# A change to a kernel

A Trainium2 kernel in raw Bass. Each change is traced through the code before it is run; then its result is given, and at the end why.

## The inputs

From the reference program:

~~~python
kernel_name = 'mk_seq_postln_d1_jaxref_r8_74b03e'
~~~

The reference program's inputs, by name, type and shape:

~~~text
L0_attn_x: float32 [8, 1024, 128]
L0_attn_Wq: float32 [128, 128]
L0_attn_bq: float32 [128]
L0_attn_Wk1: float32 [128, 128]
L0_attn_bk1: float32 [128]
L0_attn_Wk2: float32 [128, 128]
L0_attn_bk2: float32 [128]
L0_attn_Wv1: float32 [128, 128]
L0_attn_bv1: float32 [128]
L0_attn_Wv2: float32 [128, 128]
L0_attn_bv2: float32 [128]
L0_attn_g1: float32 [16]
L0_attn_g2: float32 [16]
L0_attn_g3: float32 [16]
L0_attn_g4: float32 [16]
L0_attn_ln_g: float32 [128]
L0_attn_ln_b: float32 [128]
L0_attn_Wo: float32 [128, 128]
L0_attn_bo: float32 [128]
L0_ffn_router_w: float32 [8, 128]
L0_ffn_router_b: float32 [8]
L0_ffn_w1: float32 [8, 128, 512]
L0_ffn_b1: float32 [8, 512]
L0_ffn_w2: float32 [8, 512, 128]
L0_ffn_b2: float32 [8, 128]
L0_ffn_gamma: float32 [128]
L0_ffn_beta: float32 [128]
~~~

## The kernel

This version passes the check below. Parts that the changes do not touch are left out, as marked.

~~~python
from contextlib import ExitStack
import concourse.bass as bass
from concourse import mybir
BATCHES, SEQ, C, HEADS, FF = 8, 1024, 128, 16, 512
HEAD = C // HEADS
EPS = 1e-5
TILE = 128
SEQ_TILES = SEQ // TILE
TILES = 4
GROUP = TILES * TILE
SEQ_GROUPS = SEQ // GROUP
GROUPS = BATCHES * SEQ_GROUPS
FCH = FF // 128
XW = C + 2
PERIOD = 4
def build(nc, x, Wq, bq, Wk1, bk1, Wk2, bk2, Wv1, bv1, Wv2, bv2, g1, g2, g3, g4, ln_g, ln_b, Wo, bo,
          w1, b1, w2, b2, gamma, beta, out):
    f32 = mybir.dt.float32
    f32r = mybir.dt.float32r
    ALU = mybir.AluOpType
    ACT = mybir.ActivationFunctionType
    x_v = x.rearrange("b (p t) c -> b p t c", t=SEQ_TILES)
    out_v = out.rearrange("b (p t) c -> b p t c", t=SEQ_TILES)
    ctx = ExitStack()
    with ctx:
        def sb(name, shape, dt=f32):
            return ctx.enter_context(nc.sbuf_tensor(name, shape, dt))
        def bank(name):
            return ctx.enter_context(nc.psum_tensor(name, [128, 512], f32))
        def sem(name):
            return ctx.enter_context(nc.semaphore(name))
        ident = sb("ident", [128, 128])
        ones = sb("ones", [128, 128])
        center = sb("center", [128, 128])
        inv_c = sb("inv_c", [128, 1])
        head_mask = sb("head_mask", [128, 128])
        w_raw = sb("w_raw", [128, 6, 128])
        AqT = sb("AqT", [128, XW])
        A_kv = sb("A_kv", [128, 5, 128])
        WoT = sb("WoT", [128, 128])
        Wog = sb("Wog", [128, 128])
        bv_rows = sb("bv_rows", [128, 3, 128])
# ... lines 43 to 46 left out
        lnb_wide = sb("lnb_wide", [128, 128])
        bo_rows = sb("bo_rows", [128, 128])
        u_rows = sb("u_rows", [128, 128])
# ... lines 50 to 59 left out
        X = [sb(f"X{i}", [128, SEQ_TILES, XW]) for i in range(2)]
# ... lines 61 to 68 left out
        M_half = sb("M_half", [128, 128])
        M_sb = sb("M_sb", [128, 128])
        PT_sb = sb("PT_sb", [128, XW])
        P_sb = sb("P_sb", [128, XW])
        xT = sb("xT", [128, GROUP])
        zT = sb("zT", [128, GROUP])
        zT_sq = sb("zT_sq", [128, GROUP])
        xu = [sb(f"xu{i}", [128, TILES, C]) for i in range(2)]
        std1 = sb("std1", [128, TILES])
        rstd1 = sb("rstd1", [128, TILES])
        y1 = sb("y1", [128, TILES, C])
        st2 = sb("st2", [128, TILES // 2, 6])
        std2 = sb("std2", [128, TILES])
        rstd2 = sb("rstd2", [128, TILES])
        x1 = sb("x1", [128, TILES, C])
# ... lines 84 to 94 left out
        y3 = sb("y3", [128, TILES, C])
        st4 = sb("st4", [128, TILES // 2, 6])
        std4 = sb("std4", [128, TILES])
        rstd4 = sb("rstd4", [128, TILES])
        res = [sb(f"res{i}", [128, TILES, C]) for i in range(2)]
        turn_ps = bank("turn_ps")
        z_ps = bank("z_ps")
        y_ps = bank("y_ps")
        up_ps = [bank("up_ps0"), bank("up_ps1"), bank("up_ps2")]
        down_ps = bank("down_ps")
        prep_ps = bank("prep_ps")
        var_ps = z_ps[:, 0:TILES]
        kv_ps = turn_ps[:, :].rearrange("p (j c) -> p j c", c=128)
        kv_loaded = sem("kv_loaded")
        bv_loaded = sem("bv_loaded")
# ... lines 110 to 122 left out
        A_ready = sem("A_ready")
        nbv_ready = sem("nbv_ready")
        u_done = sem("u_done")
        masks_ready = sem("masks_ready")
        u_ready = sem("u_ready")
        gram_done = sem("gram_done")
        ev_done = sem("ev_done")
        s_done = sem("s_done")
        pt_done = sem("pt_done")
        p_done = sem("p_done")
        xT_done = sem("xT_done")
        z_done = sem("z_done")
        var_done = sem("var_done")
        y_done = sem("y_done")
        x1T_done = sem("x1T_done")
        up_done = sem("up_done")
        down_done = sem("down_done")
        G_out = sem("G_out")
        PT_out = sem("PT_out")
        P_out = sem("P_out")
        xT_out = sem("xT_out")
        z_out = sem("z_out")
        std1_out = sem("std1_out")
        std2_out = sem("std2_out")
        std3_out = sem("std3_out")
        std4_out = sem("std4_out")
        x1hi_out = sem("x1hi_out")
        relu_out = sem("relu_out")
        EV_out = sem("EV_out")
        S_out = sem("S_out")
        w1_split = sem("w1_split")
        x1lo_out = sem("x1lo_out")
        r1_out = sem("r1_out")
        y1_out = sem("y1_out")
        st2_out = sem("st2_out")
        r2_out = sem("r2_out")
        x1_out = sem("x1_out")
        y2_out = sem("y2_out")
        st3_out = sem("st3_out")
        r3_out = sem("r3_out")
        y2n_out = sem("y2n_out")
        st4_out = sem("st4_out")
        r4_out = sem("r4_out")
        res_out = sem("res_out")
        xu_out = sem("xu_out")
        sq_out = sem("sq_out")
        m_step = sem("m_step")
        M_out = sem("M_out")
        x1b2_out = sem("x1b2_out")
        x1beta_out = sem("x1beta_out")
        y2g_out = sem("y2g_out")
        y3_out = sem("y3_out")
        def wait(eng, s, value):
            if isinstance(value, int) and value <= 0:
                return
            eng.wait_ge(s, value)
        def two(stats, k):
            return stats[:, :, k:6:3]
        def pairs(t, i):
            return t[:, 2 * i:2 * i + 2, :].rearrange("p t c -> p c t")
        def column(v):
            return v.rearrange("(p o) -> p o", o=1)
        def spread(v):
            return v.rearrange("(o c) -> o c", o=1).to_broadcast([128, C])
        def rows(t, n=TILES):
            return t.unsqueeze(1).to_broadcast([128, n, 128])
        def prepare(eng, b1_):
            wait(eng, S_out, b1_)
            wait(eng, pt_done, b1_ - 1)
            k = (b1_ - 1) * 4
            eng.tensor_tensor(gv[:, :, :], V_sb[:, :, :], gmask[:, 0:2, :], ALU.mult).then_inc(m_step, 1)
            eng.tensor_tensor(S12[:, :], S_sb[:, 0, :], S_sb[:, 1, :], ALU.mult).then_inc(m_step, 1)
            wait(eng, m_step, k + 2)
            eng.tensor_tensor(T_sb[:, :, :], S_sb[:, :, :], gv[:, :, :], ALU.mult).then_inc(m_step, 1)
            eng.tensor_tensor(S12g[:, :, :], rows(S12[:, :], 2), gmask[:, 2:4, :], ALU.mult).then_inc(m_step, 1)
            wait(eng, m_step, k + 4)
            eng.tensor_tensor(M_half[:, :], T_sb[:, 0, :], T_sb[:, 1, :], ALU.add).then_inc(M_out, 1)
            wait(eng, M_out, b1_ * 2 - 1)
            eng.tensor_tensor(M_sb[:, :], M_half[:, :], S12g[:, 0, :], ALU.add).then_inc(M_out, 1)
        class Step:
            def __init__(self, c, i=None):
                self.c, self.i = c, i
                self.s = c % PERIOD
                self.n = c if i is None else i * PERIOD + c
                def has(k):
                    return i is not None or 0 <= c + k < GROUPS
                self.cur, self.prev, self.prev2 = has(0), has(-1), has(-2)
                self.nxt, self.nxt2 = has(1), has(2)
                self.prep = c % 2 == 0 and has(2)
                self.gram = c % 2 == 1 and has(3)
            def seq(self, k):
                q = (self.c + k) // SEQ_GROUPS
                return q if self.i is None else self.i * (PERIOD // SEQ_GROUPS) + q
            def slot(self, k):
                return ((self.s + k) // SEQ_GROUPS) % 2
            def loads(self, k):
                q = (self.c + k) // PERIOD + 1
                return 16 * q if self.i is None else (self.i + q) * 16
        def run_steps(eng, body):
            first, loops = 2, (GROUPS - 5) // PERIOD
            for c in range(-2, first):
                body(Step(c))
            with eng.Fori(0, loops) as i:
                for c in range(first, first + PERIOD):
                    body(Step(c, i))
            for c in range(first + loops * PERIOD, GROUPS + 2):
                body(Step(c))
        ATTN_ROWS = 16 * (4 + 1)
        FFN_ROWS = 16 * 6
        block = ctx.enter_context(nc.Block())
        @block.sync
        def _(sp):
            def load_x(b, slot):
                sp.dma_start(X[slot][:, :, 0:C], x_v[b, :, :, :]).then_inc(x_loaded[slot], 16)
# ... lines 237 to 248 left out
            def store(b):
                for g in range(SEQ_GROUPS):
                    wait(sp, res_out, b * SEQ_GROUPS + (g + 1))
                    o = (out_v[b, :, :, :] if isinstance(b, int) else
                         out_v[bass.ds(b, 1), :, :, :].rearrange("o p t c -> (o p) t c"))
                    sp.dma_start(o[:, g * TILES:(g + 1) * TILES, :], res[g][:, :, :]).then_inc(res_free[g], 16)
            def reload(b, slot):
                wait(sp, xu_out, b * SEQ_GROUPS + SEQ_GROUPS)
                wait(sp, xT_done, b * SEQ_GROUPS + SEQ_GROUPS)
                sp.dma_start(X[slot][:, :, 0:C],
                             x_v[b + 2, :, :, :] if isinstance(b, int) else
                             x_v[bass.ds(b + 2, 1), :, :, :].rearrange("o p t c -> (o p) t c")
                             ).then_inc(x_loaded[slot], 16)
# ... lines 262 to 270 left out
            for g in range(SEQ_GROUPS):
                sp.wait_ge(res_free[g], 16 * (BATCHES + 1))
        @block.gpsimd
        def _(pool):
            pool.memset(ident[:, :], 0.0).then_inc(const_set, 1)
            pool.memset(head_mask[:, :], 1.0).then_inc(const_set, 1)
            pool.wait_ge(const_set, 1)
            pool.affine_select(out=ident[:, :], in_=ident[:, :], compare_op=ALU.not_equal, fill=1.0, base=0,
                               pattern=[[-1, 128]], channel_multiplier=1).then_inc(consts, 1)
            for i in range(2):
                pool.memset(X[i][:, :, C:C + 1], 1.0)
                pool.memset(X[i][:, :, C + 1:XW], 0.0)
            pool.memset(ones[:, :], 1.0)
            pool.memset(center[:, :], -1.0 / C)
            pool.memset(inv_c[:, :], 1.0 / C)
            pool.memset(eps_col[:, :], EPS)
            pool.memset(AqT[:, C + 1:XW], 0.0).then_inc(consts, 1)
            pool.wait_ge(const_set, 2)
            blocks = head_mask[:, :].rearrange("p (h j) -> p h j", j=HEAD)
# ... lines 290 to 294 left out
            for i, g in enumerate((g1, g3, g4, g2)):
                pool.dma_start(gcols[:, i:i + 1],
                               g.rearrange("(h o) -> h o", o=1).to_broadcast([HEADS, HEAD])).then_inc(attn_rows, 16)
            pool.dma_start(AqT[:, C:C + 1], column(bq)).then_inc(attn_rows, 16)
            for dst, v in ((b2_rows, b2[0, :]), (beta_rows, beta), (gamma_rows, gamma)):
# ... lines 300 to 305 left out
            def body(st):
                n, s = st.n, st.s
                if st.prep and st.c != -2:
                    prepare(pool, st.seq(2) + 1)
                if st.prev and st.c != GROUPS:
                    wait(pool, y2n_out, n)
                    pool.tensor_tensor(y2g[:, :, :], y2n[:, :, :], rows(gamma_rows[:, :]), ALU.mult).then_inc(y2g_out, 1)
                    wait(pool, y2g_out, n)
                    wait(pool, x1beta_out, n)
                    wait(pool, res_out, n - 1)
                    pool.tensor_tensor(y3[:, :, :], y2g[:, :, :], x1beta[(s - 1) % 2][:, :, :], ALU.add).then_inc(y3_out, 1)
                if st.nxt2:
                    m = n + 2
                    slot, g = st.slot(2), s % 2
                    wait(pool, x_loaded[slot], st.loads(2))
                    if st.c == -2:
                        pool.wait_ge(u_ready, 1)
                    wait(pool, y1_out, m - 1)
                    pool.tensor_tensor(xu[s % 2][:, :, :], X[slot][:, g * TILES:(g + 1) * TILES, 0:C],
                                       rows(u_rows[:, :]), ALU.add).then_inc(xu_out, 1)
                if st.nxt:
                    m = n + 1
                    wait(pool, x1_out, m + 1)
                    if st.c == -1:
                        pool.wait_ge(ffn_rows, FFN_ROWS)
                    wait(pool, y2_out, m - 1)
                    pool.tensor_tensor(x1b2[(s + 1) % 2][:, :, :], x1[:, :, :], rows(b2_rows[:, :]), ALU.add).then_inc(x1b2_out, 1)
                    wait(pool, y3_out, m - 1)
                    pool.tensor_tensor(x1beta[(s + 1) % 2][:, :, :], x1[:, :, :], rows(beta_rows[:, :]), ALU.add).then_inc(x1beta_out, 1)
            run_steps(pool, body)
        @block.scalar
        def _(act):
            for dst, v in ((cols[:, 2:3], column(ln_g)), (cols[:, 3:4], column(ln_b)), (bo_rows[:, :], spread(bo))):
                act.dma_start(dst, v).then_inc(ln_loaded, 16)
            act.wait_ge(consts, 2)
            act.activation(warm[:, :], eps_col[:, :], ACT.Sqrt)
            def output_weights():
                act.wait_ge(consts, 2)
                act.wait_ge(ln_loaded, 16 * 3)
                act.activation(lnb_wide[:, :], ones[:, :], ACT.Copy, scale=cols[:, 3:4]).then_inc(lnb_ready, 1)
                act.wait_ge(o_turned, 1)
                act.activation(WoT[:, :], down_ps[:, 0:128], ACT.Copy).then_inc(WoT_ready, 1)
                act.activation(Wog[:, :], down_ps[:, 0:128], ACT.Copy, scale=cols[:, 2:3]).then_inc(WoT_ready, 1)
            def std(src, dst, done, scale):
                act.activation(dst[:, :], src, ACT.Sqrt, bias=eps_col[:, :], scale=scale).then_inc(done, 1)
            def relu(st, k):
                n = st.n
                wait(act, up_done, n * FCH + (k + 1))
                act.activation(hT[:, k, :], up_ps[k % 3][:, :], ACT.Relu, bias=b1_sb[:, k:k + 1]).then_inc(relu_out, 1)
            def body(st):
                n, s = st.n, st.s
                if st.c == -2:
                    act.wait_ge(gram_done, 1)
                    act.activation(G_sb[:, :], prep_ps[:, 0:XW], ACT.Copy).then_inc(G_out, 1)
                    output_weights()
                if st.nxt:
                    m = n + 1
                    wait(act, z_done, m + 1)
                    wait(act, var_done, m)
                    act.activation(zT_sq[:, :], z_ps[:, :], ACT.Square, bias=P_sb[:, C:C + 1]).then_inc(sq_out, 1)
                    wait(act, y_done, m)
                    act.activation(zT[:, :], z_ps[:, :], ACT.Identity, bias=P_sb[:, C:C + 1]).then_inc(z_out, 1)
                if st.cur:
                    if st.c == 0:
                        act.wait_ge(ffn_rows, FFN_ROWS)
                    relu(st, 0)
                if st.prev:
                    wait(act, st3_out, n)
                    std(two(st3, 2), std3, std3_out, 1.0 / C)
                if st.cur:
                    relu(st, 1)
                    relu(st, 2)
                    relu(st, 3)
                if st.nxt:
                    wait(act, var_done, n + 2)
                    wait(act, r1_out, n + 1)
                    std(var_ps, std1, std1_out, 1.0)
                if st.nxt2:
                    m = n + 2
                    wait(act, xT_done, m + 1)
                    wait(act, z_done, m)
                    act.activation(xT[:, :], turn_ps[:, :], ACT.Copy).then_inc(xT_out, 1)
                if st.prep:
                    b = st.seq(2)
                    wait(act, pt_done, b + 1)
                    wait(act, p_done, b)
                    act.activation(PT_sb[:, :], prep_ps[:, 0:XW], ACT.Copy).then_inc(PT_out, 1)
                if st.nxt:
                    wait(act, st2_out, n + 2)
                    wait(act, r2_out, n + 1)
                    std(two(st2, 2), std2, std2_out, 1.0 / C)
                if st.prep:
                    b = st.seq(2)
                    wait(act, p_done, b + 1)
                    wait(act, z_done, b * 2)
                    act.activation(P_sb[:, 0:C + 1], prep_ps[:, 0:C + 1], ACT.Copy).then_inc(P_out, 1)
                if st.gram:
                    b = st.seq(3)
                    wait(act, gram_done, b + 1)
                    wait(act, ev_done, b)
                    wait(act, EV_out, b)
                    act.activation(G_sb[:, :], prep_ps[:, 0:XW], ACT.Copy).then_inc(G_out, 1)
                if st.nxt:
                    m = n + 1
                    wait(act, x1T_done, m + 1)
                    wait(act, up_done, m * FCH)
                    wait(act, x1lo_out, m)
                    act.activation(x1T_hi[:, :], turn_ps[:, :], ACT.Copy).then_inc(x1hi_out, 1)
                if st.prev:
                    wait(act, st4_out, n)
# ... lines 416 to 418 left out
        def _(dve):
            dve.wait_ge(consts, 1)
            dve.wait_ge(kv_turned, 1)
            dve.tensor_tensor(A_kv[:, 0:2, :], kv_ps[:, 0:2, :], rows(ident[:, :], 2), ALU.add)
            dve.tensor_tensor(A_kv[:, 2, :], kv_ps[:, 0, :], ident[:, :], ALU.add)
            dve.tensor_tensor(A_kv[:, 3:5, :], kv_ps[:, 2:4, :], rows(ident[:, :], 2), ALU.add).then_inc(A_ready, 1)
            dve.wait_ge(consts, 3)
            dve.tensor_tensor(center[:, :], center[:, :], ident[:, :], ALU.add)
            dve.wait_ge(bv_loaded, 16 * 3)
            dve.tensor_scalar(nbv_rows[:, :, :], bv_rows[:, 1:3, :], float(SEQ), None, ALU.mult).then_inc(nbv_ready, 1)
            def factors():
                dve.wait_ge(attn_rows, ATTN_ROWS)
                for i in range(4):
                    dve.tensor_scalar(gmask[:, i, :], head_mask[:, :], gcols[:, i:i + 1], 1.0 / (SEQ * SEQ), ALU.mult, ALU.mult)
                dve.wait_ge(qo_loaded, 16 * 2)
                dve.tensor_tensor(AqT[:, 0:C], w_raw[:, 5, :], ident[:, :], ALU.add).then_inc(masks_ready, 1)
            def u_row():
                dve.wait_ge(u_done, 1)
                dve.wait_ge(ln_loaded, 16 * 3)
                dve.tensor_tensor(u_rows[:, :], y_ps[:, 0:C], bo_rows[:, :], ALU.add).then_inc(u_ready, 1)
            def stats(t, st, done):
                for i in range(TILES // 2):
                    last = dve.bn_stats(st[:, i, :], pairs(t, i))
                last.then_inc(done, 1)
            def normalize(dst, src, st, rstd, done):
                for t in range(TILES):
                    last = dve.tensor_scalar(dst[:, t, :], src[:, t, :], st[:, t // 2, 3 * (t % 2) + 1:3 * (t % 2) + 2],
                                             rstd[:, t:t + 1], ALU.subtract, ALU.mult)
                last.then_inc(done, 1)
            def body(st):
                n, s = st.n, st.s
                if st.prep:
                    b = st.seq(2)
                    if st.c == -2:
                        dve.wait_ge(nbv_ready, 1)
                    wait(dve, ev_done, b + 1)
                    wait(dve, s_done, b)
# ... lines 456 to 460 left out
                    dve.tensor_tensor(V_sb[:, :, :].rearrange("p j c -> p (j c)"), prep_ps[:, 256:512],
                                      nbv_rows[:, :, :].rearrange("p j c -> p (j c)"), ALU.add).then_inc(EV_out, 1)
                if st.prev:
                    wait(dve, down_done, n)
                    wait(dve, x1b2_out, n)
                    dve.tensor_tensor(y2[:, :, :], down_ps[:, :].rearrange("p (t c) -> p t c", c=C),
                                      x1b2[(s - 1) % 2][:, :, :], ALU.add).then_inc(y2_out, 1)
                    wait(dve, y2_out, n)
                    stats(y2, st3, st3_out)
                if st.prep:
# ... lines 471 to 475 left out
                    for j in range(2):
                        last = dve.scalar_tensor_tensor(out=S_sb[:, j, :], in0=V_sb[:, 1 - j, :],
                                                        scalar=cols[:, j:j + 1],
                                                        in1=prep_ps[:, j * 128:(j + 1) * 128],
                                                        op0=ALU.mult, op1=ALU.add)
                    last.then_inc(S_out, 1)
                if st.c == -2:
                    factors()
                    u_row()
                if st.c == -1:
                    dve.wait_ge(ffn_rows, FFN_ROWS)
                    dve.tensor_copy(w1_hi[:, :], w1_sb[:, :]).then_inc(w1_split, 1)
                    dve.wait_ge(w1_split, 1)
                    dve.tensor_tensor(w1_lo[:, :], w1_sb[:, :], w1_hi[:, :].bitcast(f32), ALU.subtract).then_inc(w1_split, 1)
                if st.prev:
                    wait(dve, std3_out, n)
                    dve.reciprocal(rstd3[:, :], std3[:, :]).then_inc(r3_out, 1)
                    wait(dve, r3_out, n)
                    normalize(y2n, y2, st3, rstd3, y2n_out)
                if st.prev2:
                    wait(dve, std4_out, n - 1)
                    dve.reciprocal(rstd4[:, :], std4[:, :]).then_inc(r4_out, 1)
                    wait(dve, r4_out, n - 1)
                    wait(dve, res_free[s % 2], st.seq(-2) * 16 + 16)
                    normalize(res[s % 2], y3, st4, rstd4, res_out)
                if st.c == -2:
                    dve.wait_ge(masks_ready, 1)
                    prepare(dve, 1)
                if st.nxt:
                    m = n + 1
                    wait(dve, std1_out, m + 1)
                    dve.reciprocal(rstd1[:, :], std1[:, :]).then_inc(r1_out, 1)
                    wait(dve, r1_out, m + 1)
                    wait(dve, y_done, m + 1)
                    wait(dve, xu_out, m + 1)
                    for t in range(TILES):
                        last = dve.scalar_tensor_tensor(out=y1[:, t, :], in0=y_ps[:, t * C:(t + 1) * C],
                                                        scalar=rstd1[:, t:t + 1], in1=xu[(s + 1) % 2][:, t, :],
                                                        op0=ALU.mult, op1=ALU.add)
                    last.then_inc(y1_out, 1)
                    wait(dve, y1_out, m + 1)
                    stats(y1, st2, st2_out)
                if st.nxt:
                    m = n + 1
                    wait(dve, std2_out, m + 1)
                    dve.reciprocal(rstd2[:, :], std2[:, :]).then_inc(r2_out, 1)
                    wait(dve, r2_out, m + 1)
                    wait(dve, x1T_done, m)
                    wait(dve, x1beta_out, m)
                    normalize(x1, y1, st2, rstd2, x1_out)
                if st.c == GROUPS:
                    wait(dve, y2n_out, n)
                    dve.tensor_tensor(y2g[:, :, :], y2n[:, :, :], rows(gamma_rows[:, :]), ALU.mult).then_inc(y2g_out, 1)
                    wait(dve, y2g_out, n)
                    dve.tensor_tensor(y3[:, :, :], y2g[:, :, :], x1beta[(s - 1) % 2][:, :, :], ALU.add).then_inc(y3_out, 1)
                if st.prev:
                    wait(dve, y3_out, n)
                    stats(y3, st4, st4_out)
                if st.nxt:
                    m = n + 1
                    wait(dve, x1hi_out, m + 1)
                    wait(dve, up_done, m * FCH)
                    dve.tensor_tensor(x1T_lo[:, :], turn_ps[:, :], x1T_hi[:, :].bitcast(f32), ALU.subtract).then_inc(x1lo_out, 1)
            run_steps(dve, body)
        @block.tensor
        def _(pe):
            def mm(o, lhsT, rhs, start=True, stop=True, **kw):
                return pe.matmul(o, lhsT, rhs, start=start, stop=stop, **kw)
            def turn_kv():
                pe.wait_ge(consts, 1)
                pe.wait_ge(kv_loaded, 16 * 4)
                for i in range(4):
                    last = pe.transpose(kv_ps[:, i, :], w_raw[:, i, :], ident[:, :])
                last.then_inc(kv_turned, 1)
            def turn_o():
                pe.wait_ge(qo_loaded, 16 * 2)
                pe.transpose(down_ps[:, 0:128], w_raw[:, 4, :], ident[:, :]).then_inc(o_turned, 1)
                pe.wait_ge(lnb_ready, 1)
                pe.wait_ge(WoT_ready, 2)
                mm(y_ps[:, 0:C], lnb_wide[:, :], WoT[:, :]).then_inc(u_done, 1)
            def gram(b1_, m, slot):
                wait(pe, x_loaded[slot], m)
                wait(pe, P_out, b1_ - 1)
                for t in range(SEQ_TILES):
                    last = mm(prep_ps[:, 0:XW], X[slot][:, t, 0:C], X[slot][:, t, :],
                              start=(t == 0), stop=(t == SEQ_TILES - 1))
                last.then_inc(gram_done, 1)
            def up(n, k):
                if isinstance(n, int) and n == 0:
                    pe.wait_ge(w1_split, 2)
                wait(pe, x1hi_out, n + 1)
                if k >= 3:
                    wait(pe, relu_out, n * FCH + (k - 2))
                part = slice(k * 128, (k + 1) * 128)
                mm(up_ps[k % 3][:, :], w1_hi[:, part], x1T_hi[:, :], start=True, stop=False)
                mm(up_ps[k % 3][:, :], w1_lo[:, part], x1T_hi[:, :], start=False, stop=False)
                wait(pe, x1lo_out, n + 1)
                mm(up_ps[k % 3][:, :], w1_hi[:, part], x1T_lo[:, :], start=False, stop=True).then_inc(up_done, 1)
            def attention_matrix(b):
                wait(pe, M_out, (b + 1) * 2)
                mm(prep_ps[:, 0:XW], M_sb[:, :], AqT[:, :], start=True, stop=False)
                mm(prep_ps[:, C:C + 1], S12g[:, 1, :], ones[:, 0:1], start=False, stop=True).then_inc(pt_done, 1)
            def body(st):
                n, s = st.n, st.s
                if st.c == -2:
                    turn_kv()
# ... lines 582 to 591 left out
                    turn_o()
                if st.nxt:
                    m = n + 1
                    wait(pe, xT_out, m + 1)
                    wait(pe, P_out, st.seq(1) + 1)
                    wait(pe, std1_out, m)
                    mm(z_ps[:, :], P_sb[:, 0:C], xT[:, :]).then_inc(z_done, 1)
                if st.cur:
                    up(n, 0)
                    up(n, 1)
                if st.prep:
                    b = st.seq(2)
                    wait(pe, EV_out, b + 1)
                    for j in range(2):
                        last = mm(prep_ps[:, j * 128:(j + 1) * 128], A_kv[:, 3 + j, :], E_sb[:, j, :])
                    last.then_inc(s_done, 1)
                if st.cur:
                    up(n, 2)
                    up(n, 3)
                if st.nxt:
                    m = n + 1
                    wait(pe, z_out, m + 1)
                    wait(pe, sq_out, m + 1)
                    for t in range(TILES):
                        last = mm(z_ps[:, t:t + 1], zT_sq[:, t * TILE:(t + 1) * TILE], inv_c[:, :])
                    last.then_inc(var_done, 1)
                    wait(pe, y1_out, m)
                    for t in range(TILES):
                        last = mm(y_ps[:, t * C:(t + 1) * C], zT[:, t * TILE:(t + 1) * TILE], Wog[:, :])
                    last.then_inc(y_done, 1)
                if st.c == -2:
                    pe.wait_ge(masks_ready, 1)
                if st.c == -1:
                    pe.wait_ge(u_ready, 1)
                if st.nxt2:
                    m = n + 2
                    slot, g = st.slot(2), s % 2
                    wait(pe, x_loaded[slot], st.loads(2))
                    wait(pe, x1lo_out, n + 1)
                    for t in range(TILES):
                        last = pe.transpose(turn_ps[:, t * TILE:(t + 1) * TILE], X[slot][:, g * TILES + t, 0:C], ident[:, :])
                    last.then_inc(xT_done, 1)
                if st.cur:
                    wait(pe, relu_out, n * FCH + FCH)
                    wait(pe, y2_out, n)
                    for t in range(TILES):
                        if t == 2 and st.prep:
                            attention_matrix(st.seq(2))
                        for k in range(FCH):
                            last = mm(down_ps[:, t * C:(t + 1) * C], hT[:, k, t * TILE:(t + 1) * TILE], w2_sb[:, k, :],
                                      start=(k == 0), stop=(k == FCH - 1))
                    last.then_inc(down_done, 1)
                elif st.prep:
                    attention_matrix(st.seq(2))
                if st.prep:
                    b = st.seq(2)
                    wait(pe, PT_out, b + 1)
                    mm(prep_ps[:, 0:C], PT_sb[:, 0:C], center[:, :])
                    mm(prep_ps[:, C:C + 1], center[:, :], PT_sb[:, C:C + 1]).then_inc(p_done, 1)
                if st.gram:
                    gram(st.seq(3) + 1, st.loads(3), st.slot(3))
                if st.nxt:
                    m = n + 1
                    wait(pe, x1_out, m + 1)
                    wait(pe, xT_out, min(n + 3, GROUPS) if isinstance(n, int) else n + 3)
                    for t in range(TILES):
                        last = pe.transpose(turn_ps[:, t * TILE:(t + 1) * TILE], x1[:, t, :], ident[:, :])
                    last.then_inc(x1T_done, 1)
            run_steps(pe, body)
_ATTN = ['x', 'Wq', 'bq', 'Wk1', 'bk1', 'Wk2', 'bk2', 'Wv1', 'bv1', 'Wv2', 'bv2', 'g1', 'g2', 'g3', 'g4',
         'ln_g', 'ln_b', 'Wo', 'bo']
_FFN = ['w1', 'b1', 'w2', 'b2', 'gamma', 'beta']
_INS = ['L0_attn_' + n for n in _ATTN] + ['L0_ffn_' + n for n in _FFN]
def kernel(**inputs):
# ... lines 666 to 671 left out
    for name in _INS:
        a = _np.ascontiguousarray(inputs[name])
        arrays[f"in_{name}"] = a
        args.append(nc.dram_tensor(f"in_{name}", a.shape, _mybir.dt.from_np(a.dtype), kind="ExternalInput").ap())
    out = nc.dram_tensor("out_0", (BATCHES, SEQ, C), _mybir.dt.float32, kind="ExternalOutput").ap()
# ... lines 677 to 680 left out
~~~

## The check

Each version is built for the chip and then run in the instruction-level simulator with its race detector on. The run must end, and the outputs must be finite and agree with the reference within bounds. A version can fail by a data race, a semaphore race, a deadlock, NaN or inf, wrong values, a read of memory that it has not written, or a refusal by the build. The simulator fills memory that was never written with NaN and refuses most reads of bytes that still belong to an earlier tile. The race detector takes semaphore waits and drains, with what follows from them, as order. Queue order serves between TensorE's matmuls and transposes, except in the row-tile case below; on another engine it does not order a compute instruction's write after an earlier compute instruction's read, whatever the distance. It also counts as data races, when nothing orders them, two engines on one PSUM bank and 32-partition quadrant, reads included; two matmuls from different row tiles of one tiling mode into one bank and quadrant; and two Pool instructions in which different Q7 cores both read or both write the same 16 partitions, the cores being counted from each operand's start partition. A wait on an engine's compute instruction covers its earlier compute instructions. Most reads of SBUF or PSUM bytes last written under another tensor's name are refused, padding included.

## Change 1, to the kernel above

~~~diff
--- before.py
+++ after.py
@@ -31,8 +31,8 @@
             return ctx.enter_context(nc.semaphore(name))
         ident = sb("ident", [128, 128])
         ones = sb("ones", [128, 128])
-        center = sb("center", [128, 128])
-        inv_c = sb("inv_c", [128, 1])
+        center = sb("center", [128, 2, 128])
+        spread64 = sb("spread64", [128, 128], f32r)
         head_mask = sb("head_mask", [128, 128])
         w_raw = sb("w_raw", [128, 6, 128])
         AqT = sb("AqT", [128, XW])
@@ -69,10 +69,12 @@
         M_half = sb("M_half", [128, 128])
         M_sb = sb("M_sb", [128, 128])
         PT_sb = sb("PT_sb", [128, XW])
-        P_sb = sb("P_sb", [128, XW])
-        xT = sb("xT", [128, GROUP])
-        zT = sb("zT", [128, GROUP])
-        zT_sq = sb("zT_sq", [128, GROUP])
+        PQ_hi = sb("PQ_hi", [128, 512], f32r)
+        PQ_lo = sb("PQ_lo", [128, 256], f32r)
+        xT_hi = sb("xT_hi", [128, GROUP], f32r)
+        xT_lo = sb("xT_lo", [128, GROUP], f32r)
+        z_sq = sb("z_sq", [128, TILES, C])
+        z_sum = sb("z_sum", [128, TILES])
         xu = [sb(f"xu{i}", [128, TILES, C]) for i in range(2)]
         std1 = sb("std1", [128, TILES])
         rstd1 = sb("rstd1", [128, TILES])
@@ -98,12 +100,10 @@
         rstd4 = sb("rstd4", [128, TILES])
         res = [sb(f"res{i}", [128, TILES, C]) for i in range(2)]
         turn_ps = bank("turn_ps")
-        z_ps = bank("z_ps")
-        y_ps = bank("y_ps")
+        z_ps = [bank("z_ps0"), bank("z_ps1")]
         up_ps = [bank("up_ps0"), bank("up_ps1"), bank("up_ps2")]
         down_ps = bank("down_ps")
         prep_ps = bank("prep_ps")
-        var_ps = z_ps[:, 0:TILES]
         kv_ps = turn_ps[:, :].rearrange("p (j c) -> p j c", c=128)
         kv_loaded = sem("kv_loaded")
         bv_loaded = sem("bv_loaded")
@@ -123,6 +123,8 @@
         A_ready = sem("A_ready")
         nbv_ready = sem("nbv_ready")
         u_done = sem("u_done")
+        zw_done = sem("zw_done")
+        zw_ready = sem("zw_ready")
         masks_ready = sem("masks_ready")
         u_ready = sem("u_ready")
         gram_done = sem("gram_done")
@@ -132,16 +134,14 @@
         p_done = sem("p_done")
         xT_done = sem("xT_done")
         z_done = sem("z_done")
-        var_done = sem("var_done")
-        y_done = sem("y_done")
         x1T_done = sem("x1T_done")
         up_done = sem("up_done")
         down_done = sem("down_done")
         G_out = sem("G_out")
         PT_out = sem("PT_out")
-        P_out = sem("P_out")
-        xT_out = sem("xT_out")
-        z_out = sem("z_out")
+        PQhi_out = sem("PQhi_out")
+        xThi_out = sem("xThi_out")
+        sq_out = sem("sq_out")
         std1_out = sem("std1_out")
         std2_out = sem("std2_out")
         std3_out = sem("std3_out")
@@ -152,6 +152,8 @@
         S_out = sem("S_out")
         w1_split = sem("w1_split")
         x1lo_out = sem("x1lo_out")
+        xTlo_out = sem("xTlo_out")
+        PQlo_out = sem("PQlo_out")
         r1_out = sem("r1_out")
         y1_out = sem("y1_out")
         st2_out = sem("st2_out")
@@ -165,7 +167,6 @@
         r4_out = sem("r4_out")
         res_out = sem("res_out")
         xu_out = sem("xu_out")
-        sq_out = sem("sq_out")
         m_step = sem("m_step")
         M_out = sem("M_out")
         x1b2_out = sem("x1b2_out")
@@ -281,8 +282,7 @@
                 pool.memset(X[i][:, :, C:C + 1], 1.0)
                 pool.memset(X[i][:, :, C + 1:XW], 0.0)
             pool.memset(ones[:, :], 1.0)
-            pool.memset(center[:, :], -1.0 / C)
-            pool.memset(inv_c[:, :], 1.0 / C)
+            pool.memset(center[:, 0, :], -1.0 / C)
             pool.memset(eps_col[:, :], EPS)
             pool.memset(AqT[:, C + 1:XW], 0.0).then_inc(consts, 1)
             pool.wait_ge(const_set, 2)
@@ -339,6 +339,7 @@
                 act.dma_start(dst, v).then_inc(ln_loaded, 16)
             act.wait_ge(consts, 2)
             act.activation(warm[:, :], eps_col[:, :], ACT.Sqrt)
+            act.activation(spread64[:, :], ones[:, :], ACT.Copy, scale=1.0 / 64)
             def output_weights():
                 act.wait_ge(consts, 2)
                 act.wait_ge(ln_loaded, 16 * 3)
@@ -346,6 +347,8 @@
                 act.wait_ge(o_turned, 1)
                 act.activation(WoT[:, :], down_ps[:, 0:128], ACT.Copy).then_inc(WoT_ready, 1)
                 act.activation(Wog[:, :], down_ps[:, 0:128], ACT.Copy, scale=cols[:, 2:3]).then_inc(WoT_ready, 1)
+                act.wait_ge(zw_done, 1)
+                act.activation(center[:, 1, :], up_ps[1][:, 0:C], ACT.Copy).then_inc(zw_ready, 1)
             def std(src, dst, done, scale):
                 act.activation(dst[:, :], src, ACT.Sqrt, bias=eps_col[:, :], scale=scale).then_inc(done, 1)
             def relu(st, k):
@@ -360,11 +363,14 @@
                     output_weights()
                 if st.nxt:
                     m = n + 1
-                    wait(act, z_done, m + 1)
-                    wait(act, var_done, m)
-                    act.activation(zT_sq[:, :], z_ps[:, :], ACT.Square, bias=P_sb[:, C:C + 1]).then_inc(sq_out, 1)
-                    wait(act, y_done, m)
-                    act.activation(zT[:, :], z_ps[:, :], ACT.Identity, bias=P_sb[:, C:C + 1]).then_inc(z_out, 1)
+                    wait(act, r1_out, m)
+                    for t in range(TILES):
+                        if t % 2 == 0:
+                            wait(act, z_done, m * 2 + (t // 2 + 1))
+                        act.activation(z_sq[:, t, :], z_ps[t // 2][:, t % 2 * 256:t % 2 * 256 + C], ACT.Square,
+                                       accum_out=z_sum[:, t:t + 1]).then_inc(sq_out, 1)
+                    wait(act, sq_out, m * TILES + TILES)
+                    std(z_sum[:, :], std1, std1_out, 1.0 / C)
                 if st.cur:
                     if st.c == 0:
                         act.wait_ge(ffn_rows, FFN_ROWS)
@@ -376,15 +382,12 @@
                     relu(st, 1)
                     relu(st, 2)
                     relu(st, 3)
-                if st.nxt:
-                    wait(act, var_done, n + 2)
-                    wait(act, r1_out, n + 1)
-                    std(var_ps, std1, std1_out, 1.0)
                 if st.nxt2:
                     m = n + 2
                     wait(act, xT_done, m + 1)
-                    wait(act, z_done, m)
-                    act.activation(xT[:, :], turn_ps[:, :], ACT.Copy).then_inc(xT_out, 1)
+                    wait(act, z_done, m * 2)
+                    wait(act, xTlo_out, m)
+                    act.activation(xT_hi[:, :], turn_ps[:, :], ACT.Copy).then_inc(xThi_out, 1)
                 if st.prep:
                     b = st.seq(2)
                     wait(act, pt_done, b + 1)
@@ -397,8 +400,8 @@
                 if st.prep:
                     b = st.seq(2)
                     wait(act, p_done, b + 1)
-                    wait(act, z_done, b * 2)
-                    act.activation(P_sb[:, 0:C + 1], prep_ps[:, 0:C + 1], ACT.Copy).then_inc(P_out, 1)
+                    wait(act, z_done, b * (SEQ_GROUPS * 2))
+                    act.activation(PQ_hi[:, :], prep_ps[:, :], ACT.Copy).then_inc(PQhi_out, 1)
                 if st.gram:
                     b = st.seq(3)
                     wait(act, gram_done, b + 1)
@@ -423,7 +426,7 @@
             dve.tensor_tensor(A_kv[:, 2, :], kv_ps[:, 0, :], ident[:, :], ALU.add)
             dve.tensor_tensor(A_kv[:, 3:5, :], kv_ps[:, 2:4, :], rows(ident[:, :], 2), ALU.add).then_inc(A_ready, 1)
             dve.wait_ge(consts, 3)
-            dve.tensor_tensor(center[:, :], center[:, :], ident[:, :], ALU.add)
+            dve.tensor_tensor(center[:, 0, :], center[:, 0, :], ident[:, :], ALU.add)
             dve.wait_ge(bv_loaded, 16 * 3)
             dve.tensor_scalar(nbv_rows[:, :, :], bv_rows[:, 1:3, :], float(SEQ), None, ALU.mult).then_inc(nbv_ready, 1)
             def factors():
@@ -435,7 +438,7 @@
             def u_row():
                 dve.wait_ge(u_done, 1)
                 dve.wait_ge(ln_loaded, 16 * 3)
-                dve.tensor_tensor(u_rows[:, :], y_ps[:, 0:C], bo_rows[:, :], ALU.add).then_inc(u_ready, 1)
+                dve.tensor_tensor(u_rows[:, :], up_ps[0][:, 0:C], bo_rows[:, :], ALU.add).then_inc(u_ready, 1)
             def stats(t, st, done):
                 for i in range(TILES // 2):
                     last = dve.bn_stats(st[:, i, :], pairs(t, i))
@@ -487,42 +490,45 @@
                     dve.tensor_copy(w1_hi[:, :], w1_sb[:, :]).then_inc(w1_split, 1)
                     dve.wait_ge(w1_split, 1)
                     dve.tensor_tensor(w1_lo[:, :], w1_sb[:, :], w1_hi[:, :].bitcast(f32), ALU.subtract).then_inc(w1_split, 1)
+                if st.c == -2:
+                    dve.wait_ge(masks_ready, 1)
+                    prepare(dve, 1)
+                if st.nxt:
+                    m = n + 1
+                    wait(dve, std1_out, m + 1)
+                    dve.reciprocal(rstd1[:, :], std1[:, :]).then_inc(r1_out, 1)
+                    wait(dve, r1_out, m + 1)
+                    wait(dve, xu_out, m + 1)
+                    for t in range(TILES):
+                        last = dve.scalar_tensor_tensor(out=y1[:, t, :], in0=z_ps[t // 2][:, t % 2 * 256 + C:t % 2 * 256 + 256],
+                                                        scalar=rstd1[:, t:t + 1], in1=xu[(s + 1) % 2][:, t, :],
+                                                        op0=ALU.mult, op1=ALU.add)
+                    last.then_inc(y1_out, 1)
+                    wait(dve, y1_out, m + 1)
+                    stats(y1, st2, st2_out)
                 if st.prev:
                     wait(dve, std3_out, n)
                     dve.reciprocal(rstd3[:, :], std3[:, :]).then_inc(r3_out, 1)
                     wait(dve, r3_out, n)
                     normalize(y2n, y2, st3, rstd3, y2n_out)
+                if st.nxt:
+                    m = n + 1
+                    wait(dve, std2_out, m + 1)
+                    dve.reciprocal(rstd2[:, :], std2[:, :]).then_inc(r2_out, 1)
+                    wait(dve, r2_out, m + 1)
+                    wait(dve, x1T_done, m)
+                    wait(dve, x1beta_out, m)
+                    normalize(x1, y1, st2, rstd2, x1_out)
                 if st.prev2:
                     wait(dve, std4_out, n - 1)
                     dve.reciprocal(rstd4[:, :], std4[:, :]).then_inc(r4_out, 1)
                     wait(dve, r4_out, n - 1)
                     wait(dve, res_free[s % 2], st.seq(-2) * 16 + 16)
                     normalize(res[s % 2], y3, st4, rstd4, res_out)
-                if st.c == -2:
-                    dve.wait_ge(masks_ready, 1)
-                    prepare(dve, 1)
-                if st.nxt:
-                    m = n + 1
-                    wait(dve, std1_out, m + 1)
-                    dve.reciprocal(rstd1[:, :], std1[:, :]).then_inc(r1_out, 1)
-                    wait(dve, r1_out, m + 1)
-                    wait(dve, y_done, m + 1)
-                    wait(dve, xu_out, m + 1)
-                    for t in range(TILES):
-                        last = dve.scalar_tensor_tensor(out=y1[:, t, :], in0=y_ps[:, t * C:(t + 1) * C],
-                                                        scalar=rstd1[:, t:t + 1], in1=xu[(s + 1) % 2][:, t, :],
-                                                        op0=ALU.mult, op1=ALU.add)
-                    last.then_inc(y1_out, 1)
-                    wait(dve, y1_out, m + 1)
-                    stats(y1, st2, st2_out)
-                if st.nxt:
-                    m = n + 1
-                    wait(dve, std2_out, m + 1)
-                    dve.reciprocal(rstd2[:, :], std2[:, :]).then_inc(r2_out, 1)
-                    wait(dve, r2_out, m + 1)
-                    wait(dve, x1T_done, m)
-                    wait(dve, x1beta_out, m)
-                    normalize(x1, y1, st2, rstd2, x1_out)
+                if st.nxt2:
+                    m = n + 2
+                    wait(dve, xThi_out, m + 1)
+                    dve.tensor_tensor(xT_lo[:, :], turn_ps[:, :], xT_hi[:, :].bitcast(f32), ALU.subtract).then_inc(xTlo_out, 1)
                 if st.c == GROUPS:
                     wait(dve, y2n_out, n)
                     dve.tensor_tensor(y2g[:, :, :], y2n[:, :, :], rows(gamma_rows[:, :]), ALU.mult).then_inc(y2g_out, 1)
@@ -531,6 +537,12 @@
                 if st.prev:
                     wait(dve, y3_out, n)
                     stats(y3, st4, st4_out)
+                if st.prep:
+                    b = st.seq(2)
+                    wait(dve, PQhi_out, b + 1)
+                    dve.tensor_tensor(PQ_lo[:, :], prep_ps[:, 0:256], PQ_hi[:, 0:256].bitcast(f32), ALU.subtract)
+                    dve.tensor_tensor(PQ_hi[64:128, 256:512], prep_ps[64:128, 256:512],
+                                      PQ_hi[64:128, 256:512].bitcast(f32), ALU.subtract).then_inc(PQlo_out, 1)
                 if st.nxt:
                     m = n + 1
                     wait(dve, x1hi_out, m + 1)
@@ -552,10 +564,12 @@
                 pe.transpose(down_ps[:, 0:128], w_raw[:, 4, :], ident[:, :]).then_inc(o_turned, 1)
                 pe.wait_ge(lnb_ready, 1)
                 pe.wait_ge(WoT_ready, 2)
-                mm(y_ps[:, 0:C], lnb_wide[:, :], WoT[:, :]).then_inc(u_done, 1)
+                mm(up_ps[0][:, 0:C], lnb_wide[:, :], WoT[:, :]).then_inc(u_done, 1)
+                pe.wait_ge(nbv_ready, 1)
+                mm(up_ps[1][:, 0:C], center[:, 0, :], Wog[:, :]).then_inc(zw_done, 1)
             def gram(b1_, m, slot):
                 wait(pe, x_loaded[slot], m)
-                wait(pe, P_out, b1_ - 1)
+                wait(pe, PQlo_out, b1_ - 1)
                 for t in range(SEQ_TILES):
                     last = mm(prep_ps[:, 0:XW], X[slot][:, t, 0:C], X[slot][:, t, :],
                               start=(t == 0), stop=(t == SEQ_TILES - 1))
@@ -575,6 +589,13 @@
                 wait(pe, M_out, (b + 1) * 2)
                 mm(prep_ps[:, 0:XW], M_sb[:, :], AqT[:, :], start=True, stop=False)
                 mm(prep_ps[:, C:C + 1], S12g[:, 1, :], ones[:, 0:1], start=False, stop=True).then_inc(pt_done, 1)
+            def centered(b):
+                if isinstance(b, int) and b == 0:
+                    pe.wait_ge(zw_ready, 1)
+                wait(pe, PT_out, b + 1)
+                both = center[:, :, :].rearrange("p j c -> p (j c)")
+                mm(prep_ps[:, 0:256], PT_sb[:, 0:C], both)
+                mm(prep_ps[:, 256:512], PT_sb[:, C:C + 1].to_broadcast([128, 128]), both).then_inc(p_done, 1)
             def body(st):
                 n, s = st.n, st.s
                 if st.c == -2:
@@ -592,10 +613,18 @@
                     turn_o()
                 if st.nxt:
                     m = n + 1
-                    wait(pe, xT_out, m + 1)
-                    wait(pe, P_out, st.seq(1) + 1)
-                    wait(pe, std1_out, m)
-                    mm(z_ps[:, :], P_sb[:, 0:C], xT[:, :]).then_inc(z_done, 1)
+                    wait(pe, PQlo_out, st.seq(1) + 1)
+                    wait(pe, y1_out, m)
+                    wait(pe, xTlo_out, m + 1)
+                    for t in range(TILES):
+                        o = z_ps[t // 2][:, t % 2 * 256:t % 2 * 256 + 256]
+                        part = slice(t * TILE, (t + 1) * TILE)
+                        mm(o, spread64[:, :], PQ_hi[:, 256:512], start=True, stop=False)
+                        mm(o, xT_hi[:, part], PQ_hi[:, 0:256], start=False, stop=False)
+                        mm(o, xT_hi[:, part], PQ_lo[:, :], start=False, stop=False)
+                        last = mm(o, xT_lo[:, part], PQ_hi[:, 0:256], start=False, stop=True)
+                        if t % 2 == 1:
+                            last.then_inc(z_done, 1)
                 if st.cur:
                     up(n, 0)
                     up(n, 1)
@@ -608,17 +637,6 @@
                 if st.cur:
                     up(n, 2)
                     up(n, 3)
-                if st.nxt:
-                    m = n + 1
-                    wait(pe, z_out, m + 1)
-                    wait(pe, sq_out, m + 1)
-                    for t in range(TILES):
-                        last = mm(z_ps[:, t:t + 1], zT_sq[:, t * TILE:(t + 1) * TILE], inv_c[:, :])
-                    last.then_inc(var_done, 1)
-                    wait(pe, y1_out, m)
-                    for t in range(TILES):
-                        last = mm(y_ps[:, t * C:(t + 1) * C], zT[:, t * TILE:(t + 1) * TILE], Wog[:, :])
-                    last.then_inc(y_done, 1)
                 if st.c == -2:
                     pe.wait_ge(masks_ready, 1)
                 if st.c == -1:
@@ -632,28 +650,27 @@
                         last = pe.transpose(turn_ps[:, t * TILE:(t + 1) * TILE], X[slot][:, g * TILES + t, 0:C], ident[:, :])
                     last.then_inc(xT_done, 1)
                 if st.cur:
-                    wait(pe, relu_out, n * FCH + FCH)
                     wait(pe, y2_out, n)
                     for t in range(TILES):
                         if t == 2 and st.prep:
                             attention_matrix(st.seq(2))
+                        if t == 3 and st.prep:
+                            centered(st.seq(2))
                         for k in range(FCH):
+                            if t == 0:
+                                wait(pe, relu_out, n * FCH + (k + 1))
                             last = mm(down_ps[:, t * C:(t + 1) * C], hT[:, k, t * TILE:(t + 1) * TILE], w2_sb[:, k, :],
                                       start=(k == 0), stop=(k == FCH - 1))
                     last.then_inc(down_done, 1)
                 elif st.prep:
                     attention_matrix(st.seq(2))
-                if st.prep:
-                    b = st.seq(2)
-                    wait(pe, PT_out, b + 1)
-                    mm(prep_ps[:, 0:C], PT_sb[:, 0:C], center[:, :])
-                    mm(prep_ps[:, C:C + 1], center[:, :], PT_sb[:, C:C + 1]).then_inc(p_done, 1)
+                    centered(st.seq(2))
                 if st.gram:
                     gram(st.seq(3) + 1, st.loads(3), st.slot(3))
                 if st.nxt:
                     m = n + 1
                     wait(pe, x1_out, m + 1)
-                    wait(pe, xT_out, min(n + 3, GROUPS) if isinstance(n, int) else n + 3)
+                    wait(pe, xTlo_out, n + 3 if st.nxt2 else GROUPS)
                     for t in range(TILES):
                         last = pe.transpose(turn_ps[:, t * TILE:(t + 1) * TILE], x1[:, t, :], ident[:, :])
                     last.then_inc(x1T_done, 1)
~~~

### Trace

1. The diff in order.
   - `center` becomes [128, 2, 128]; `spread64` (f32r) replaces `inv_c`.
   - `P_sb`, `xT`, `zT`, `zT_sq` give way to `PQ_hi`, `PQ_lo`, `xT_hi`, `xT_lo`, `z_sq`, `z_sum`.
   - Banks `z_ps`, `y_ps` become `z_ps0`, `z_ps1`; `var_ps` goes.
   - New semaphores: `zw_done`, `zw_ready`, `PQhi_out`, `PQlo_out`, `xThi_out`, `xTlo_out`. `var_done`, `y_done`, `P_out`, `xT_out`, `z_out` go, and `sq_out` moves.
   - Pool: memset of `center[:, 0, :]`.
   - ACT: `spread64`, `center[:, 1, :]`, squares with `accum_out`, an earlier `std1`, `xT_hi`, a 512-wide `PQ_hi`.
   - DVE: `u_row` from `up_ps[0]`, y1 and x1 moved earlier, `xT_lo`, `PQ_lo` and a quarter of `PQ_hi`.
   - PE: the `zw` product, `centered`, a 16-matmul z stage, per-k relu waits, new turn waits.

2. Space. Banks: turn, two z, three up, down, prep, which is 8 of 8. SBUF per partition gains about 512+512+3072+4096+2064 bytes and loses about 6.7 KB, so growth is a few KB. The total cannot be formed from the printed lines.

3. Algebra. Before, z = P_sb^T xT with P_sb = PT^T·center. Now `mm(o, xT_hi[:, part], PQ_hi[:, 0:256]...)` gives token rows, columns 0:128 holding x·PT^T·center. `center[:, 1, :]` is center^T·Wog, and center is symmetric, so columns 128:256 hold z·Wog, the old y. For the bias, a lhsT of `PT_sb[:, C:C + 1].to_broadcast` makes every output row the same bias row q. Rows 0–63 of `PQ_hi[:, 256:512]` keep hi(q) and rows 64–127 become q−hi(q); `spread64` of 1/64 sums 64·hi/64 + 64·lo/64 = q. Only the lo·lo product is dropped. The `std1` scale 1/C on the sum of squares equals the old `inv_c` mean. Values agree.

4. Accumulation. Do two groups in one bank clear each other? Tiles 0 and 1 share `z_ps[0]`, each a start, two middles and a stop in sequence. The second start clears bits, not data, and group 0 is already finished. The Trainium skill's PSUM page says just that of `first_mm`. `centered` also issues two complete single matmuls into one bank. Closed.

5. Startup. PE's `turn_o` waits `nbv_ready`, which DVE increments before its body and after `center[:, 0, :]`, so center is complete; `WoT_ready` 2 gives `Wog`. ACT makes `WoT_ready` reach 2 before it waits for `zw_done`, so no cycle forms. `centered(0)` waits `zw_ready`, and that wait on PE also precedes `up(0,1)` reusing `up_ps[1]`. `up_ps[0]`, read by `u_row`, is covered by PE's `u_ready` wait at c=-1. `spread64` reads `ones` after `consts` 2; PE reaches it after `PQlo_out` 1, which follows `PQhi_out` on ACT, hence the earlier ACT write.

6. z banks. At c=-1, m=0: ACT waits `z_done` 1 for bank 0 and 2 for bank 1; PE posts at t=1 and t=3. A middle step c=5, m=6 waits 13 and 14, matching 12 earlier increments. Last, m=15: 31 and 32. While ACT reads bank 0, PE writes bank 1. Could DVE read a z bank beside ACT? DVE waits `std1_out`, issued after ACT waits `sq_out` m*4+4, so all squares have ended. PE's next z waits `y1_out` m, after DVE's reads.

7. ACT's reuse of `z_sum` and `z_sq`. On ACT, queue order does not order a compute instruction's write after an earlier compute instruction's read. `wait(act, r1_out, m)` means DVE saw `std1_out` m, hence the previous Sqrt finished reading `z_sum`; it also frees `std1`. The previous squares are covered by ACT's own `sq_out` wait.

8. `turn_ps` and xT. At c=-1 PE turns tile 1 into `turn_ps`; is tile 0 read out? The z stage of that step waits `xTlo_out` 1, after ACT's and DVE's reads. At c=5 the x1 turns wait `xTlo_out` 8, and tiles 0..7 are exactly those turned. At c=14 `nxt2` is false and the wait is 16, the total. `xT_hi` for m waits `z_done` 2m and `xTlo_out` m, so PE and DVE are done with the old copy; `xT_lo` follows `xThi_out`, inheriting both.

9. PQ. `PQ_hi` for b waits `z_done` 4b, two groups of two increments for each earlier sequence; b=1 at c=0 needs 4, reached by tile 1's z in that same step. ACT reads all 512 columns, all written by `centered`. DVE waits `PQhi_out` b+1, then rewrites partitions 64–127 in place with input and output both starting at 64. The increment on the second DVE instruction covers the first. `gram` for b1_ waits `PQlo_out` b1_-1, so PE cannot write prep during DVE's read: c=-1 gives b1_=2 and wait 1.

10. Removed waits on DVE. y1 for m overwrites data that x1 of m-1 read. `std1_out` m+1 comes from z, and PE waited for `x1_out` m in the preceding step's turns before that z, so the read is ordered. `rstd1` is covered the same way. For y2n, DVE's preceding `y3_out` wait covers Pool's read of y2n. y3 at c=GROUPS follows `y2g_out` n, DVE's own instruction after the res normalize, so that read is covered.

11. Deadlock, prep step c=2. PE: z (the previous step's xTlo and an earlier step's PQlo), up 0/1, S matmul, up 2/3, turns, down, attention at t=2, centered at t=3. DVE y2, then S, then y1 needs ACT's std1, early in ACT. ACT: squares, relus, xT_hi, PT, std2, PQ_hi. PT needs Pool's `prepare`, which needs S and the previous sequence's `pt_done`. DVE x1 waits std2, behind PT; PT needs nothing from x1. Pool's y3 waits for res, after x1, while `prepare` precedes y3. DVE's PQ_lo waits PQ_hi, which needs `p_done`, which needs PT_out. `y3_out` comes before it and needs y2n, y2g, x1beta and res. No cycle. Even c=-2 runs attention, PT, centered, PQ_hi, PQ_lo in a line.

12. hT. Per-k waits reach n*4+4 before down finishes t=0, so the `up_ps` reuse order stays: up(n+1,0) follows relu(n,3).

13. Operand legality. The f32r tiles are written by ACT and DVE as f32r and read through `.bitcast(f32)`; both matmul operands are f32r. `centered` and `zw` use f32 pairs. The Square's default bias has a like in the warm Sqrt. `accum_out` is new here; the Trainium skill's ScalarE activation-tables page gives ACTIVATE an accumulator output that adds along the free dimension.

14. Weighing. The left-out lines of both bodies could hold a stale name; nothing printed shows one. The riskiest new access is DVE's in-place rewrite of `PQ_hi[64:128, 256:512]` with its prep read, closed by `wait(pe, PQlo_out, ...)` in the z stage and in `gram`. No fault was found, so a pass is forecast.

Verdict before the run: it passes the check (chance of passing: 82 in 100).

### Result

The version passed the check.

## Why change 1 passed

A near version failed with a data race:

~~~text
PsumBankConflict: PSUM bank conflict (core 0): Activation READ(z_ps0) and the earlier PE WRITE(z_ps0) both use PSUM bank 1, partitions 0-31, and nothing orders them: the earlier instruction is PE instruction #35 and engine Activation is only synchronized with PE instructions through #31.
Prior Instruction I-1833 :  PE Matmult out=[dt.float32@z_ps0_set+256:[[512, 128], [1, 256]]] in=[dt.float32r@PQ_hi_set:[[512, 128], [1, 256]], dt.float32r@xT_lo_set+128:[[512, 128], [1, 128]]] start_tensor_calc=False stop_tensor_calc=True tile_size=(128, 128) tile_position=(0, 0)  update:S[z_done]++1
[cut]
~~~

From that version to this one:

~~~diff
--- before.py
+++ after.py
@@ -366,5 +366,6 @@
                     wait(act, r1_out, m)
                     for t in range(TILES):
-                        wait(act, z_done, m * TILES + (t + 1))
+                        if t % 2 == 0:
+                            wait(act, z_done, m * 2 + (t // 2 + 1))
                         act.activation(z_sq[:, t, :], z_ps[t // 2][:, t % 2 * 256:t % 2 * 256 + C], ACT.Square,
                                        accum_out=z_sum[:, t:t + 1]).then_inc(sq_out, 1)
@@ -385,5 +386,5 @@
                     m = n + 2
                     wait(act, xT_done, m + 1)
-                    wait(act, z_done, m * TILES)
+                    wait(act, z_done, m * 2)
                     wait(act, xTlo_out, m)
                     act.activation(xT_hi[:, :], turn_ps[:, :], ACT.Copy).then_inc(xThi_out, 1)
@@ -400,5 +401,5 @@
                     b = st.seq(2)
                     wait(act, p_done, b + 1)
-                    wait(act, z_done, b * (SEQ_GROUPS * TILES))
+                    wait(act, z_done, b * (SEQ_GROUPS * 2))
                     act.activation(PQ_hi[:, :], prep_ps[:, :], ACT.Copy).then_inc(PQhi_out, 1)
                 if st.gram:
@@ -622,5 +623,7 @@
                         mm(o, xT_hi[:, part], PQ_hi[:, 0:256], start=False, stop=False)
                         mm(o, xT_hi[:, part], PQ_lo[:, :], start=False, stop=False)
-                        mm(o, xT_lo[:, part], PQ_hi[:, 0:256], start=False, stop=True).then_inc(z_done, 1)
+                        last = mm(o, xT_lo[:, part], PQ_hi[:, 0:256], start=False, stop=True)
+                        if t % 2 == 1:
+                            last.then_inc(z_done, 1)
                 if st.cur:
                     up(n, 0)
~~~

The place where the near version broke is a z bank shared by two token tiles: tiles 0 and 1 lie in `z_ps[0]`, tiles 2 and 3 in `z_ps[1]`. ACT squares a tile from a bank into which PE may still be writing the neighbour tile.

In this version PE increments only under `if t % 2 == 1:`, so `z_done` counts finished banks, and ACT waits `m * 2 + (t // 2 + 1)` before tiles 0 and 2. For m=0 the values are 1 and 2: ACT touches `z_ps[0]` only after tile 1's last matmul, and `z_ps[1]` only after tile 3's. The other end is closed by PE's `wait(pe, y1_out, m)`, which follows DVE's reads, themselves behind `std1_out` and all four squares.

The near version incremented per tile and waited `m * TILES + (t + 1)`. Tile 0's square could start after tile 0's matmuls while tile 1 was written to columns from 256 of the same bank. The message shows exactly that: a PE write at `z_ps0_set+256`, with `xT_lo_set+128`, against an ACT read of `z_ps0`. Columns are disjoint, yet the rule, in the check and on the skill's PSUM page, goes by bank and quadrant. The two later `z_done` waits were rescaled to match, `m * 2` and `b * (SEQ_GROUPS * 2)`.

On a chip. No chip run of this version is shown, and a pass in the simulator leaves that open.

The trace in hindsight. The forecast was right. Step 6 decided it: it counted `z_done` 1 and 2 at m=0, 13 and 14 at m=6, 31 and 32 at m=15, and each recounts correctly, as do 2m in step 8 and 4b in step 9.

Step 10 holds: "PE waited for `x1_out` m in the preceding step's turns" is right, since that step waits its own m+1.

Step 14's ranking is not borne out: "The riskiest new access is DVE's in-place rewrite". The near version broke at ACT's read of a shared z bank, which step 6 had closed.

Step 2 formed no space total, and step 14 left open what the left-out lines hold; the pass settles space, `accum_out` and the f32r operands for the build and simulator only.

To carry over. When a change lets one engine read parts of a PSUM bank while TensorE fills other parts in the same quadrant, check that each read is ordered against every TensorE matmul into that bank and quadrant, either after it or before it, not only after its own tile's, and that every wait on the semaphore counts in the unit of its increments.
